# A change to a kernel

A Trainium2 kernel in raw Bass. Each change is traced through the code before it is run; then its result is given, and at the end why.

## The inputs

The reference program's inputs, by name, type and shape:

~~~text
x: float32 [6250, 128]
src: int32 [100000]
dst: int32 [100000]
edge_attr_16: float32 [100000, 16]
edge_attr_64: float32 [100000, 64]
edge_type_4: int32 [100000]
L0_gnn_eps: float32 []
L0_gnn_W1: float32 [128, 128]
L0_gnn_b1: float32 [128]
L0_gnn_gamma1: float32 [128]
L0_gnn_beta1: float32 [128]
L0_gnn_a1: float32 []
L0_gnn_W2: float32 [128, 128]
L0_gnn_b2: float32 [128]
L0_gnn_gamma2: float32 [128]
L0_gnn_beta2: float32 [128]
L0_gnn_a2: float32 []
L1_gnn_W_node: float32 [128, 128]
L1_gnn_b_node: float32 [128]
L1_gnn_W_edge: float32 [64, 128]
L1_gnn_b_edge: float32 [128]
L1_gnn_lyr_We: float32 [2, 128, 128]
L1_gnn_lyr_be: float32 [2, 128]
L1_gnn_lyr_W: float32 [2, 128, 128]
L1_gnn_att_src: float32 [2, 128]
L1_gnn_att_dst: float32 [2, 128]
L1_gnn_lyr_bias: float32 [2, 128]
L2_gnn_rel_emb: float32 [4, 8]
L2_gnn_W_l: float32 [4, 128, 512]
L2_gnn_b_l: float32 [4, 512]
L2_gnn_W_r: float32 [4, 128, 512]
L2_gnn_b_r: float32 [4, 512]
L2_gnn_W_e: float32 [4, 24, 512]
L2_gnn_att: float32 [4, 4, 128]
L2_gnn_bias: float32 [4, 128]
L2_gnn_gate: float32 [4]
L2_gnn_g1: float32 [128]
L2_gnn_bt1: float32 [128]
L2_gnn_g2: float32 [128]
L2_gnn_bt2: float32 [128]
L2_gnn_Wf1: float32 [128, 256]
L2_gnn_bf1: float32 [256]
L2_gnn_Wf2: float32 [256, 128]
L2_gnn_bf2: float32 [128]
L3_gnn_W: float32 [128, 128]
L3_gnn_b: float32 [128]
~~~

## The kernel

This version passes the check below. Parts that the changes do not touch are left out, as marked.

~~~python
from contextlib import ExitStack
import numpy as np
import concourse.bass as bass
import concourse.mybir as mybir
F32 = mybir.dt.float32
I32 = mybir.dt.int32
BF16 = mybir.dt.bfloat16
ALU = mybir.AluOpType
ACT = mybir.ActivationFunctionType
AX_X = mybir.AxisListType.X
ENG = mybir.EngineType
P = 128
N, E, F = 6250, 100000, 128
NB = -(-N // P)
NP = NB * P
LAST = N - (NB - 1) * P
BATCH = 8
TILES = -(-((E + NB * (P - 1)) // P) // BATCH) * BATCH
G = -(-TILES // P)
SLOTS = G * P
IT = P * G
# ... lines 22 to 24 left out
R, H, HC, DE, DR = 4, 4, 512, 16, 8
TROW = F + 2
ROW = F + 1
LROW = HC + H
LAG = 3
PAIR = 2
BIG = 1e38
FAR = 1 << 20
# ... lines 33 to 40 left out
    def up(self, by=1):
        self.n += by
        return self.h, by
    def at(self, count, by=1):
        return self.h, self.base + count * by
    def now(self):
        return self.h, self.n
class Kernel:
# ... lines 49 to 51 left out
    def begin(self, *names):
        out = []
        for n in names:
            if n not in self.sems:
                self.sems[n] = Sem(self.ctx.enter_context(self.nc.semaphore(n)))
            self.sems[n].base = self.sems[n].n
            out.append(self.sems[n])
        return out
    def slots(self, name, count):
        return self.begin(*(f"{name}{j}" for j in range(count)))
    def sb(self, name, cols, dt=F32, rows=P, ctx=None):
# ... lines 63 to 65 left out
        return (ctx or self.ctx).enter_context(self.nc.sbuf_tensor(name, [rows, cols], dt))
# ... lines 67 to 76 left out
def make_constants(k):
# ... lines 78 to 83 left out
    filled, counted = k.begin("filled", "counted")
# ... lines 85 to 106 left out
def turn_tensor(e, k, c, src, banks, turned):
    for bank, (lo, hi) in zip(banks, HALVES):
        for g in range(lo, hi):
            t = e.transpose(k.psum[bank][:, (g - lo) * P:(g - lo + 1) * P], src(g), c["ident"][:, :])
# ... lines 111 to 117 left out
def scan_view(src):
    view = src.rearrange("q (p g) -> q g p", g=G)
# ... lines 120 to 124 left out
def plan_tiles(k, c, dst_all, recs, ed):
    for n in ("acc_row", "blk_row", "edge_row"):
        ed[n] = k.sb(n, IT, I32, rows=1)
    ed["src"] = k.sb("src_idx", IT, I32)
    for n in ("local", "valid", "type", "dst"):
        ed[n] = k.sb("e_" + n, IT)
    for n in ("same_prev", "same_next", "type_scan", "add_prev", "add_next", "pre_mul", "suf_mul", "pre_add",
              "suf_add"):
        ed[n] = k.sb(n, SLOTS)
    ed["flags"] = k.sb("flag_rows", 4 * P, rows=R)
    with ExitStack() as own:
        sb = lambda n, w, dt=F32, rows=P: k.sb(n, w, dt, rows, own)
# ... lines 137 to 142 left out
        blk, first, left, tmp = sb("t_blk", IT), sb("t_first", IT), sb("t_left", IT), sb("t_tmp", IT)
# ... lines 144 to 146 left out
        loaded, counted, dve, asked, summed, widened = k.begin("loaded", "counted", "dve", "asked", "summed", "widened")
        with k.nc.Block() as block:
# ... lines 149 to 170 left out
            def _(e):
# ... lines 172 to 200 left out
                for h in range(2):
# ... lines 202 to 210 left out
                    e.tensor_tensor(left[:, s], k.psum[5 + h][:, 0:half], first[:, s], ALU.subtract
                                    ).then_inc(*dve.up())
                e.wait_ge(*dve.now())
                e.tensor_scalar(ed["valid"][:, :], left[:, :], c["slot_col"][:, 0:1], None, ALU.is_gt)
# ... lines 215 to 222 left out
        dve, asked, turned, scanned, recs_in = k.begin("dve", "asked", "turned", "scanned", "pool_dma0")
        with k.nc.Block() as block:
            @block.gpsimd
            def _(e):
                e.wait_ge(*asked.at(1))
                for g in range(G):
                    e.indirect_dma_start(
                        rec_i[:, g * 3 * P:(g + 1) * 3 * P], None, recs[:, :].rearrange("(a b) c -> a (b c)", b=P),
                        bass.IndirectOffsetOnAxis(ap=starts[:, g:g + 1], axis=1)).then_inc(*recs_in.up(16))
# ... lines 232 to 250 left out
            def _(e):
# ... lines 252 to 261 left out
                e.tensor_tensor(ed["src"][:, :], srcf[:, :], ed["valid"][:, :], ALU.mult).then_inc(*dve.up())
# ... lines 263 to 295 left out
def reduce_tiles(k, own, tag, kind, count):
    return {"kind": kind, "count": count,
            "out": [[k.sb(f"{tag}_{d}{j}", SLOTS, ctx=own) for j in range(count)] for d in "fb"],
            "ends": k.sb(f"{tag}_ends", 2 * count, ctx=own),
            "rows": k.sb(f"{tag}_rows", 2 * P, rows=count, ctx=own),
            "carry_rows": k.sb(f"{tag}_carry_rows", 2 * P + 2, rows=count, ctx=own),
            "carry": k.sb(f"{tag}_carry", 2 * count, ctx=own)}
def reduce_tensor(e, k, c, t, ends_in, first, ends_out):
    C = t["count"]
# ... lines 305 to 312 left out
def reduce_vector(e, k, ed, t, vals, dve, ends_in, ends_out, first, done):
    C, outs, rows, carry_rows, ends = t["count"], t["out"], t["rows"], t["carry_rows"], t["ends"]
# ... lines 315 to 334 left out
    e.tensor_copy(rows[:, :], k.psum[0][0:C, 0:2 * P]).then_inc(*dve.up())
    e.wait_ge(*dve.now())
    e.tensor_tensor_scan(carry_rows[:, 1:P + 1], ed["flags"][0:C, f0 * P:(f0 + 1) * P], rows[:, 0:P], neutral,
                         op0, op1).then_inc(*dve.up())
    e.wait_ge(*dve.now())
    e.tensor_tensor_scan(carry_rows[:, P + 1:2 * P + 1][:, ::-1], ed["flags"][0:C, (f0 + 1) * P:(f0 + 2) * P][:, ::-1],
                         rows[:, P:2 * P][:, ::-1], neutral, op0, op1).then_inc(*ends_in.up())
# ... lines 342 to 357 left out
def cols_tensor(e, k, c, rows, turned, out_v, out_s):
    for g, (lo, hi) in enumerate(GROUPS):
# ... lines 360 to 362 left out
        for b in range(lo, hi):
            t = e.transpose(bank[:, (b - lo) * P:(b - lo + 1) * P], rows[:, b * P:(b + 1) * P], c["ident"][:, :])
# ... lines 365 to 409 left out
        e.tensor_tensor(o3, o3, gain.unsqueeze(1).to_broadcast([P, NB, F]), ALU.mult).then_inc(*dve.up())
        e.wait_ge(*dve.now())
        e.tensor_tensor(o3, o3, shift.unsqueeze(1).to_broadcast([P, NB, F]), ALU.add).then_inc(*dve.up())
def norm_scalar(e, stat, x, out, centred, squared, varied, rooted, turn=0):
    x3, o3 = blocks3(x), blocks3(out)
    for j, (lo, hi) in enumerate(QUARTERS):
        e.wait_ge(*centred.at(4 * turn + j + 1))
        e.square(o3[:, lo:hi, :], x3[:, lo:hi, :]).then_inc(*squared.up())
# ... lines 418 to 435 stand in the diff
        rows = [k.sb(f"{name}_rows{j}", PAIR * width, ctx=own) for j in range(NG)]
        hot = [k.sb(f"{name}_hot{j}", P, ctx=own) for j in range(NS)]
        got = k.slots("pool_dma", NG)
        filled, hot_made, product, added = k.begin("filled", "hot_made", "product", "added")
# ... lines 440 to 446 stand in the diff
                for i in range(TILES):
                    j, n = divmod(i, PAIR)
                    if n == 0:
                        e.wait_ge(*got[j % NG].at(PAIR * (j // NG + 1), 16))
                    e.wait_ge(*hot_made.at(i + 1))
                    if i >= NBANK:
                        e.wait_ge(*added.at(i - NBANK + 1))
                    e.matmul(k.psum[i % NBANK][:, 0:width], hot[i % NS][:, :],
                             rows[j % NG][:, n * width:(n + 1) * width], start=True, stop=True).then_inc(*product.up())
            @block.vector
            def _(e):
                if width > F:
                    for j in range(NG):
                        e.memset(rows[j][:, :].rearrange("p (n f) -> p n f", n=PAIR)[:, :, F:width], 1.0
                                 ).then_inc(*filled.up())
                e.memset(acc[:, :], 0.0).then_inc(*filled.up())
                for i in range(TILES + LAG):
                    if i < TILES:
                        if i >= NS:
                            e.wait_ge(*product.at(i - NS + 1))
                        e.tensor_scalar(hot[i % NS][:, :], c["node_iota"][:, :], ed["local"][:, i:i + 1], None,
                                        ALU.is_equal).then_inc(*hot_made.up())
                    j = i - LAG
                    if j >= 0:
                        if j % BATCH == 0:
                            at = k.regs(ENG.DVE, ed["acc_row"], j, BATCH, (NB - 1) * ROW)
                        e.wait_ge(*product.at(j + 1))
                        into = acc[:, bass.ds(at[j % BATCH], width)]
# ... lines 475 to 481 stand in the diff
        w1, w2 = k.sb("gin_w1", F, ctx=own), k.sb("gin_w2", F, ctx=own)
        h, cols = k.sb("gin_h", NP, ctx=own), k.sb("gin_cols", NP, ctx=own)
        stat = k.sb("ln0_stat", 3 * NB, ctx=own)
        loads = [(par[:, 0:1], broadcast_row(w["L0_gnn_eps"])), (par[:, 1:2], broadcast_row(w["L0_gnn_a1"])),
                 (par[:, 2:3], broadcast_row(w["L0_gnn_a2"])), (w1[:, :], w["L0_gnn_W1"]), (w2[:, :], w["L0_gnn_W2"])]
        for j, n in enumerate(("b1", "gamma1", "beta1", "b2", "gamma2", "beta2")):
            loads.append((par[:, 3 + j:4 + j], w["L0_gnn_" + n].unsqueeze(1)))
        q = lambda a: par[:, a:a + 1]
        layers = ((w1, 3, 1), (w2, 6, 2))
        pieces = NP // CH
        loaded, dve, mixed, turned, out_v, out_s, product, biased = k.begin(
            "loaded", "dve", "mixed", "turned", "out_v", "out_s", "product", "biased")
        meaned, act, activated = k.begin("meaned", "act", "activated")
        norm = k.begin(*NORM)
        with k.nc.Block() as block:
            @block.sync
            def _(e):
                for dst, src in loads:
                    e.dma_start(dst, src).then_inc(*loaded.up(16))
            @block.tensor
            def _(e):
# ... lines 503 to 507 left out
                for layer, (wt, b0, slope) in enumerate(layers):
                    if layer:
                        e.wait_ge(*activated.at(layer))
                    for j in range(pieces):
                        if j >= 4:
                            e.wait_ge(*biased.at(layer * pieces + j - 3))
# ... lines 514 to 524 left out
            def _(e):
                cols_scalar(e, k, cols, turned, out_s)
                e.wait_ge(*loaded.at(len(loads), 16))
                for layer, (wt, b0, slope) in enumerate(layers):
                    for j in range(pieces):
                        e.wait_ge(*product.at(layer * pieces + j + 1))
                        e.activation(h[:, j * CH:(j + 1) * CH], k.psum[j % 4][:, 0:CH], ACT.Identity,
                                     bias=par[:, b0:b0 + 1]).then_inc(*biased.up())
                    e.wait_ge(*meaned.at(2 * layer + 1))
                    e.activation(cols[:, 0:N], h[:, 0:N], ACT.Square, accum_out=q(10)).then_inc(*act.up())
                    e.wait_ge(*meaned.at(2 * layer + 2))
# ... lines 536 to 543 left out
            def _(e):
# ... lines 545 to 551 left out
                for layer, (wt, b0, slope) in enumerate(layers):
                    e.wait_ge(*biased.at((layer + 1) * pieces))
# ... lines 554 to 558 left out
                    e.wait_ge(*act.at(2 * layer + 1))
                    e.tensor_scalar(q(10), q(10), 1.0 / N, LN_EPS, ALU.mult, ALU.add).then_inc(*meaned.up())
                    e.wait_ge(*act.at(2 * layer + 2))
# ... lines 562 to 580 left out
def gat_input(k, c, w, x, h):
    with ExitStack() as pre:
        cols, wt = k.sb("gat_in_cols", NP, ctx=pre), k.sb("gat_in_w", F, ctx=pre)
        bn = k.sb("gat_in_b", F, ctx=pre)
        loaded, turned, out_v, out_s, product, taken = k.begin("loaded", "turned", "out_v", "out_s", "product", "taken")
# ... lines 586 to 609 left out
def gat_nodes(k, c, w, layer, g, node, bias, table):
    nd = lambda j: node[:, j * NB:(j + 1) * NB]
    name = f"gat{layer}"
    with ExitStack() as pre:
# ... lines 614 to 618 left out
        tv = table[:, :].rearrange("(b p) f -> p b f", p=P)
        loaded, turned, out_v, out_s, product, taken = k.begin("loaded", "turned", "out_v", "out_s", "product", "taken")
        dve, tailed, stored = k.begin("dve", "tailed", "stored")
        with k.nc.Block() as block:
            @block.sync
            def _(e):
                for dst, src in ((wt[:, :], w["L1_gnn_lyr_W"][layer]),
                                 (att[:, 0:F], broadcast_row(w["L1_gnn_att_src"][layer])),
                                 (att[:, F:2 * F], broadcast_row(w["L1_gnn_att_dst"][layer])),
                                 (bias[:, :], broadcast_row(w["L1_gnn_lyr_bias"][layer]))):
                    e.dma_start(dst, src).then_inc(*loaded.up(16))
# ... lines 630 to 646 left out
            def _(e):
                e.memset(tail[:, :], 1.0).then_inc(*dve.up())
                cols_vector(e, k, cols, turned, out_v)
                e.wait_ge(*taken.at(len(GROUPS)))
                e.wait_ge(*out_v.now())
                for j in (0, 1):
                    e.wait_ge(*dve.now())
                    e.tensor_tensor(blocks3(cols), blocks3(g), att[:, j * F:(j + 1) * F].unsqueeze(1).to_broadcast(
                        [P, NB, F]), ALU.mult).then_inc(*dve.up())
                    e.wait_ge(*dve.now())
# ... lines 657 to 663 stand in the diff
        NR, NJ = 3, 4
        rows = [k.sb(f"{name}_in{j}", BATCH * TROW, ctx=mid) for j in range(NR)]
        junk = [k.sb(f"{name}_pick{j}", P, ctx=mid) for j in range(NJ)]
        passes = [(1, dB), (0, sB)]
        got, kept = k.slots("pool_dma", NR), k.slots("kept", NR)
        spread, spread_out, taken, zeroed = k.begin("spread", "spread_out", "taken", "zeroed")
        picks = k.slots("pick", NJ)
        with k.nc.Block() as block:
            @block.gpsimd
            def _(e):
                for j in range(TILES // BATCH):
                    s = j % NR
                    if j >= NR:
                        e.wait_ge(*taken.at(j - NR + 1))
# ... lines 678 to 683 stand in the diff
            @block.sync
            def _(e):
                for j in range(TILES // BATCH):
                    s = j % NR
                    e.wait_ge(*got[s].at((j // NR + 1) * BATCH, 16))
                    e.dma_start(spill[:, j * BATCH * TROW:(j + 1) * BATCH * TROW], rows[s][:, :]
                                ).then_inc(*kept[s].up(16))
                for s in range(NR):
                    e.wait_ge(*kept[s].at(len(range(s, TILES // BATCH, NR)), 16))
            @block.tensor
            def _(e):
                for n, (j, out) in enumerate(passes):
                    for g, (lo, hi) in enumerate(GROUPS):
                        m = n * len(GROUPS) + g
                        if m >= 4:
                            e.wait_ge(*spread_out.at(m - 3))
                        for b in range(lo, hi):
                            t = e.matmul(k.psum[4 + m % 4][:, (b - lo) * P:(b - lo + 1) * P],
                                         nd(j)[:, b:b + 1].to_broadcast([P, P]), c["ident"][:, :], start=True, stop=True)
                        t.then_inc(*spread.up())
            @block.scalar
            def _(e):
                for n, (j, out) in enumerate(passes):
                    for g, (lo, hi) in enumerate(GROUPS):
                        m = n * len(GROUPS) + g
                        e.wait_ge(*spread.at(m + 1))
                        e.copy(out[:, lo * P:hi * P], k.psum[4 + m % 4][:, 0:(hi - lo) * P]).then_inc(*spread_out.up())
                for j in range(TILES // BATCH):
                    s = j % NR
                    e.wait_ge(*got[s].at((j // NR + 1) * BATCH, 16))
                    e.copy(sp[:, j * BATCH:(j + 1) * BATCH].unsqueeze(2), rows[s][:, :].rearrange(
                        "p (t f) -> p t f", f=TROW)[:, :, TROW - 1:TROW]).then_inc(*taken.up())
            @block.vector
            def _(e):
                for t in (sp, dp, sdp):
                    e.memset(t[:, TILES:IT], 0.0)
                e.wait_ge(*spread_out.at(2 * len(GROUPS)))
                for i in range(TILES):
                    if i % BATCH == 0:
                        at = k.regs(ENG.DVE, ed["blk_row"], i, BATCH, (NB - 1) * P)
                    for a, (tabl, out) in enumerate(((dB, dp), (sB, sdp))):
# ... lines 725 to 727 left out
                        e.scalar_tensor_tensor(
                            out=junk[z][:, :], in0=c["node_iota"][:, :], scalar=ed["local"][:, i:i + 1],
                            in1=tabl[:, bass.ds(at[i % BATCH], P)], op0=ALU.is_equal, op1=ALU.mult,
                            accum_out=out[:, i:i + 1]).then_inc(*picks[z].up())
def gat_softmax(k, c, ed, name, sp, dp, sdp):
    with ExitStack() as soft:
# ... lines 734 to 736 left out
        dve, turned, ends_in, ends_out, asked, act, reduced = k.begin(
            "dve", "turned", "ends_in", "ends_out", "asked", "act", "reduced")
        with k.nc.Block() as block:
            @block.tensor
            def _(e):
                turn_tensor(e, k, c, scan_view(sp[:, :]), (2, 3), turned)
# ... lines 743 to 746 left out
                turn_tensor(e, k, c, scan_view(sp[:, :]), (2, 3), turned)
# ... lines 748 to 751 left out
            def _(e):
                e.wait_ge(*asked.at(1))
                e.activation(sp[:, :], sp[:, :], ACT.Exp).then_inc(*act.up())
                e.wait_ge(*asked.at(2))
                e.activation(sdp[:, :], sdp[:, :], ACT.Exp).then_inc(*act.up())
            @block.vector
            def _(e):
# ... lines 759 to 766 left out
                leaky_sum(sp[:, :], sp[:, :], dp[:, :])
                to_slots_vector(e, k, mxp, (4, 5), turned, 2, dve)
                e.wait_ge(*dve.now())
                e.tensor_tensor(mxp[:, :], mxp[:, :], sdp[:, :], ALU.max).then_inc(*dve.up())
                e.wait_ge(*dve.now())
                leaky_sum(mxp[:, :], mxp[:, :], dp[:, :])
                e.wait_ge(*dve.now())
                e.tensor_tensor(sp[:, :], sp[:, :], mxp[:, :], ALU.subtract).then_inc(*dve.up())
                e.wait_ge(*dve.now())
                e.tensor_scalar(sp[:, :], sp[:, :], 0.0, None, ALU.min).then_inc(*asked.up())
                leaky_sum(sdp[:, :], sdp[:, :], dp[:, :])
                e.wait_ge(*dve.now())
                e.tensor_tensor(sdp[:, :], sdp[:, :], mxp[:, :], ALU.subtract).then_inc(*asked.up())
# ... lines 780 to 785 left out
                e.tensor_tensor(mxp[:, :], mxp[:, :], sdp[:, :], ALU.add).then_inc(*dve.up())
# ... lines 787 to 789 left out
                e.tensor_tensor(sp[:, :], sp[:, :], mxp[:, :], ALU.mult)
def gat_sum(k, c, ed, name, sp, acc, spill):
    with ExitStack() as late:
        NR, NS, NBANK = 3, 6, 6
        rows = [k.sb(f"{name}_back{j}", BATCH * TROW, ctx=late) for j in range(NR)]
        hot = [k.sb(f"{name}_hot{j}", P, BF16, ctx=late) for j in range(NS)]
        hotw = [k.sb(f"{name}_hotw{j}", P, ctx=late) for j in range(NS)]
        back = k.slots("kept", NR)
        filled, hot_made, scaled, product, added = k.begin("filled", "hot_made", "scaled", "product", "added")
        with k.nc.Block() as block:
            @block.sync
            def _(e):
                for j in range(TILES // BATCH):
                    if j >= NR:
                        e.wait_ge(*product.at((j - NR + 1) * BATCH))
                    e.dma_start(rows[j % NR][:, :], spill[:, j * BATCH * TROW:(j + 1) * BATCH * TROW]
                                ).then_inc(*back[j % NR].up(16))
            @block.scalar
            def _(e):
                for i in range(TILES):
# ... lines 810 to 812 left out
                    e.mul(hotw[i % NS][:, :], hot[i % NS][:, :], sp[:, i:i + 1]).then_inc(*scaled.up())
            @block.tensor
            def _(e):
                for i in range(TILES):
                    j, n = divmod(i, BATCH)
                    if n == 0:
                        e.wait_ge(*back[j % NR].at(j // NR + 1, 16))
# ... lines 820 to 822 left out
                    e.matmul(k.psum[i % NBANK][:, 0:F + 1], hotw[i % NS][:, :],
                             rows[j % NR][:, n * TROW:n * TROW + F + 1], start=True, stop=True).then_inc(*product.up())
            @block.vector
            def _(e):
                e.memset(acc[:, :], 0.0).then_inc(*filled.up())
                for i in range(TILES + LAG):
# ... lines 829 to 834 left out
                    if j >= 0:
                        if j % BATCH == 0:
                            at = k.regs(ENG.DVE, ed["acc_row"], j, BATCH, (NB - 1) * ROW)
                        e.wait_ge(*product.at(j + 1))
                        into = acc[:, bass.ds(at[j % BATCH], ROW)]
                        add = e.tensor_tensor(into, into, k.psum[j % NBANK][:, 0:ROW], ALU.add)
                        add.wait_op(*(added.now() if j else filled.at(1)), "sem-ge").then_inc(*added.up())
def gat_layer(k, c, ed, w, layer, g, x, acc, table, spill):
    name = f"gat{layer}"
    with ExitStack() as own:
        node = k.sb(name + "_node", 3 * NB, ctx=own)
        sp, dp, sdp = (k.sb(f"{name}_{n}", IT, ctx=own) for n in ("src_term", "dst_term", "self_term"))
# ... lines 847 to 853 stand in the diff
        dve, = k.begin("dve")
        norm = k.begin(*NORM)
        with k.nc.Block() as block:
            @block.vector
            def _(e):
                e.tensor_scalar(rest, acc3[:, :, F], -1.0, 1.0, ALU.mult, ALU.add).then_inc(*dve.up())
                e.wait_ge(*dve.now())
                e.tensor_scalar(rest, rest, 0.0, None, ALU.max).then_inc(*dve.up())
# ... lines 862 to 868 left out
                if layer == 1:
# ... lines 870 to 872 left out
            if layer == 1:
# ... lines 874 to 883 left out
def rel_tables(k, c, ed, w, x, acc, tabs, t):
    left, right, attr_rows, type_rows = tabs
    attr_in, score, edge_w, attp, gate = w["attr"], t["score"], t["edge_w"], t["attp"], t["gate"]
    with ExitStack() as pre:
        sb = lambda n, cols, dt=F32, rows=P: k.sb(n, cols, dt, rows, pre)
# ... lines 889 to 892 left out
        w32, w_rest = score[:, 3 * HC:3 * HC + LROW], score[:, 3 * HC + LROW:3 * HC + 2 * LROW]
        attr32 = score[:, 3 * HC + 2 * LROW:3 * HC + 2 * LROW + EC]
# ... lines 895 to 899 left out
        out_rows = [sb(f"rel_out{j}", R * LROW) for j in range(2)]
# ... lines 901 to 910 left out
        sides = (("L2_gnn_W_l", "L2_gnn_b_l", left), ("L2_gnn_W_r", "L2_gnn_b_r", right))
        gq = lambda a, n=1: gate[:, a:a + n]
        turned, out_v, out_s, loaded, dve = k.begin("turned", "out_v", "out_s", "loaded", "dve")
        att_split, packed, widened, gated, exped, typed = k.begin(
            "att_split", "packed", "widened", "gated", "exped", "typed")
        part_out = k.slots("part_out", 3)
        attr_got, cast, residual, weights, linear = k.begin("attr_got", "cast", "residual", "weights", "linear")
        folded, fold, product, biased, lin_product, lin_biased = k.begin(
            "folded", "fold", "product", "biased", "lin_product", "lin_biased")
        stored = k.slots("row_out", 2)
        with k.nc.Block() as block:
            @block.sync
            def _(e):
                for dst, src in loads:
                    e.dma_start(dst, src).then_inc(*loaded.up(16))
# ... lines 926 to 1008 left out
            def _(e):
                cols_vector(e, k, cols, turned, out_v)
                for out, base in ((t["idx_l"], "src"), (t["idx_r"], "dst")):
# ... lines 1012 to 1023 left out
                e.tensor_reduce(w32[:, HC:LROW], att_of_row.rearrange("p (h c) -> p h c", c=F), AX_X, ALU.add
                                ).then_inc(*dve.up())
                split_vector(e, w32, w_rest, lambda j: edge_w[:, j * LROW:(j + 1) * LROW], dve, dve)
                e.wait_ge(*dve.now())
                e.tensor_copy(edge_w[0:DE * R, 2 * LROW:3 * LROW], edge_w[0:DE * R, 0:LROW])
# ... lines 1029 to 1041 left out
                for side in range(2):
# ... lines 1043 to 1059 left out
                    for src, dst in ((wl, w_lin), (bl, b_lin)):
                        e.wait_ge(*linear.now())
                        e.tensor_tensor(scratch, src[:, :], att_all[:, :], ALU.mult).then_inc(*dve.up())
# ... lines 1063 to 1066 left out
                    for b in range(NB):
# ... lines 1068 to 1071 left out
                        for r in range(R):
                            m = n * R + r
                            e.wait_ge(*product.at(m + 1))
                            e.tensor_tensor(ob[:, r * LROW:r * LROW + HC], k.psum[m % 5][:, 0:HC],
                                            bl[:, r * HC:(r + 1) * HC], ALU.add).then_inc(*biased.up())
                        e.wait_ge(*lin_product.at(n + 1))
                        e.tensor_tensor(ob[:, :].rearrange("p (r f) -> p r f", f=LROW)[:, :, HC:LROW],
# ... lines 1079 to 1081 left out
def rel_scores(k, c, ed, tabs, t, acc):
    left, right, attr_rows, type_rows = tabs
    score, edge_w, attp = t["score"], t["edge_w"], t["attp"]
    with ExitStack() as mid:
        sb = lambda n, cols, dt=F32, rows=P: k.sb(n, cols, dt, rows, mid)
        NG, NA, NX, NE, NF, AHEAD, LIN = 6, 3, 3, 4, 3, 2, 128
        W = BATCH * P
        spare = NB * ROW // (PAIR * LROW)
        pairs = [acc[:, j * PAIR * LROW:(j + 1) * PAIR * LROW] for j in range(spare)]
        pairs += [sb(f"pair{j}", PAIR * LROW)[:, :] for j in range(2 * NG - spare)]
        lefts, rights = pairs[0:NG], pairs[NG:2 * NG]
        feats = [sb(f"feat{j}", 2 * W, BF16) for j in range(NF)]
        types = [sb(f"types{j}", W, BF16) for j in range(NF)]
        positive = [sb(f"positive{j}", HC) for j in range(NA)]
        lin = sb("lin_score", IT * H)
        bank_x, bank_a, bank_l = (0, 1, 2), (3, 4, 5, 6), 7
        right_in, left_in = k.slots("pool_dma", NG), k.begin(*(f"pool_dma{NG + j}" for j in range(NG)))
        feat_in = k.slots("feat_in", NF)
        masked, edge_made, summed, relued, scored, padded, lin_added, lin_out = k.begin(
            "masked", "edge_made", "summed", "relued", "scored", "padded", "lin_added", "lin_out")
        side = lambda buf, i: buf[(i // PAIR) % NG][:, (i % PAIR) * LROW:(i % PAIR) * LROW + HC]
        tail = lambda buf, j: buf[j % NG].rearrange("p (n f) -> p n f", f=LROW)[:, :, HC:LROW]
        spans = [(lo, min(lo + LIN, TILES)) for lo in range(0, TILES, LIN)]
        with k.nc.Block() as block:
            @block.gpsimd
            def _(e):
                for i in range(TILES):
                    j, n = divmod(i, PAIR)
                    for tab, idx, to, got, used in ((right, t["idx_r"], rights, right_in, edge_made),
                                                    (left, t["idx_l"], lefts, left_in, relued)):
# ... lines 1112 to 1117 stand in the diff
            @block.sync
            def _(e):
                for j in range(TILES // BATCH):
                    at = k.regs(ENG.SP, ed["edge_row"], j * BATCH, BATCH, E)
                    if j >= NF:
                        e.wait_ge(*edge_made.at((j - NF + 1) * BATCH))
                    e.dma_start(types[j % NF][:, :], type_rows[1:1 + R, j * W:(j + 1) * W].partition_broadcast(P // R)
                                ).then_inc(*feat_in[j % NF].up(16))
                    for n in range(BATCH):
                        for half in range(2):
                            rows = attr_rows[half * 2 * DE:(half + 1) * 2 * DE, bass.ds(at[n], P)]
                            e.dma_start(feats[j % NF][:, half * W + n * P:half * W + (n + 1) * P],
                                        rows.unsqueeze(1).to_broadcast([2 * DE, R, P])).then_inc(*feat_in[j % NF].up(16))
            @block.tensor
            def _(e):
                for i in range(TILES):
                    j, n = divmod(i, BATCH)
# ... lines 1135 to 1139 left out
                             start=True, stop=True)
                    if i >= NX:
                        e.wait_ge(*summed.at(i - NX + 1))
                    if i % LIN == 0 and i:
                        e.wait_ge(*lin_out.at(i // LIN))
                    x = k.psum[bank_x[i % NX]][:, 0:HC]
                    straight = k.psum[bank_l][:, i % LIN * H:(i % LIN + 1) * H]
                    for q, half in enumerate((0, 0, 1)):
                        m = feats[j % NF][:, half * W + n * P:half * W + (n + 1) * P]
                        e.matmul(straight, m, edge_w[:, q * LROW + HC:(q + 1) * LROW], start=(q == 0), stop=(q == 2))
                        e.matmul(x, m, edge_w[:, q * LROW:q * LROW + HC], start=(q == 0), stop=False)
                    if i % PAIR == 0:
                        e.wait_ge(*right_in[(i // PAIR) % NG].at(PAIR * (i // PAIR // NG + 1), 16))
                    e.matmul(x, c["ident"][:, :], side(rights, i), start=False, stop=True).then_inc(*edge_made.up())
            @block.scalar
            def _(e):
                for i in range(TILES):
                    e.wait_ge(*summed.at(i + 1))
                    if i >= NA:
                        e.wait_ge(*scored.at(i - NA + 1))
                    e.activation(positive[i % NA][:, :], side(lefts, i), ACT.Relu, scale=0.8).then_inc(*relued.up())
            @block.vector
            def _(e):
                def mask(j):
                    e.wait_ge(*feat_in[j % NF].at((1 + 2 * BATCH) * (j // NF + 1), 16))
# ... lines 1165 to 1167 left out
                e.memset(score[:, TILES * H:IT * H], 0.0).then_inc(*padded.up())
                e.memset(lin[:, TILES * H:IT * H], 0.0).then_inc(*padded.up())
                for step in range(TILES + AHEAD):
                    i = step
                    if i < TILES:
                        if i == 0:
                            mask(0)
                        if i % BATCH == 0 and i + BATCH < TILES:
                            mask(i // BATCH + 1)
                        j, xs = i // PAIR, side(lefts, i)
                        if i % PAIR == 0:
                            e.wait_ge(*left_in[j % NG].at(PAIR * (j // NG + 1), 16))
                            e.wait_ge(*right_in[j % NG].at(PAIR * (j // NG + 1), 16))
                            e.tensor_tensor(lin[:, i * H:(i + PAIR) * H].rearrange("p (n h) -> p n h", h=H),
                                            tail(lefts, j), tail(rights, j), ALU.add).then_inc(*lin_added.up())
                        e.wait_ge(*edge_made.at(i + 1))
                        e.tensor_tensor(xs, xs, k.psum[bank_x[i % NX]][:, 0:HC], ALU.add).then_inc(*summed.up())
                        if i + 1 in [hi for lo, hi in spans]:
                            lo = i // LIN * LIN
                            part = lin[:, lo * H:(i + 1) * H]
                            e.wait_ge(*lin_added.now())
                            e.tensor_tensor(part, part, k.psum[bank_l][:, 0:(i + 1 - lo) * H], ALU.add
                                            ).then_inc(*lin_out.up())
                    i = step - AHEAD
                    if i >= 0:
# ... lines 1193 to 1205 left out
def rel_softmax(k, c, ed, t, hot, pen, acc, h):
    gate = t["gate"]
    with ExitStack() as soft:
# ... lines 1209 to 1212 left out
        for kind in ("max", "sum"):
            with ExitStack() as part:
# ... lines 1215 to 1217 left out
                dve, turned, ends_in, ends_out, act, reduced, masked, hidden, weighed = k.begin(
# ... lines 1219 to 1282 left out
                            e.wait_ge(*dve.now())
                            e.tensor_tensor(sc[:, :], sc[:, :], pick[:, :], ALU.mult).then_inc(*weighed.up())
                            to_slots_vector(e, k, w_out, (4, 5), turned, 0, dve)
                            e.wait_ge(*dve.now())
                            e.tensor_copy(sview, w_out[:, :])
def rel_sum(k, c, ed, left, t, acc):
    score = t["score"]
    with ExitStack() as late:
        NG, NS, NBANK = 12, 5, 6
        rows = [k.sb(f"msg{j}", PAIR * LROW, ctx=late) for j in range(NG)]
        hot = [k.sb(f"rhot{j}", P, ctx=late) for j in range(NS)]
        hotw = [k.sb(f"rhotw{j}", H * P, ctx=late) for j in range(NS)]
        got = k.slots("pool_dma", NG)
        filled, hot_made, scaled_v, scaled_s, product, added = k.begin(
            "filled", "hot_made", "scaled_v", "scaled_s", "product", "added")
# ... lines 1298 to 1304 stand in the diff
                    e.wait_ge(*hot_made.at(i + 1))
                    if i >= NS:
                        e.wait_ge(*product.at(i - NS + 1))
                    for h in (2, 3):
                        e.mul(hotw[i % NS][:, h * P:(h + 1) * P], hot[i % NS][:, :], score[:, i * H + h:i * H + h + 1]
                              ).then_inc(*scaled_s.up())
            @block.tensor
            def _(e):
                for i in range(TILES):
                    j, n = divmod(i, PAIR)
                    if n == 0:
                        e.wait_ge(*got[j % NG].at(PAIR * (j // NG + 1), 16))
                    if i >= NBANK:
                        e.wait_ge(*added.at(i - NBANK + 1))
                    for h in range(H):
                        e.wait_ge(*(scaled_v if h < 2 else scaled_s).at(2 * i + h % 2 + 1))
                        m = e.matmul(k.psum[i % NBANK][:, 0:F], hotw[i % NS][:, h * P:(h + 1) * P],
                                     rows[j % NG][:, n * LROW + h * F:n * LROW + (h + 1) * F], start=(h == 0), stop=(h == H - 1))
                    m.then_inc(*product.up())
            @block.vector
            def _(e):
                e.memset(acc[:, :], 0.0).then_inc(*filled.up())
                for i in range(TILES + LAG):
                    if i < TILES:
# ... lines 1329 to 1338 left out
                    if j >= 0:
                        if j % BATCH == 0:
                            at = k.regs(ENG.DVE, ed["acc_row"], j, BATCH, (NB - 1) * ROW)
                        e.wait_ge(*product.at(j + 1))
                        into = acc[:, bass.ds(at[j % BATCH], F)]
                        add = e.tensor_tensor(into, into, k.psum[j % NBANK][:, 0:F], ALU.add)
                        add.wait_op(*(added.now() if j else filled.at(1)), "sem-ge").then_inc(*added.up())
def rel_ffn(k, c, w, t, x, acc):
    gate, b_row = t["gate"], t["b_row"]
    with ExitStack() as tail:
# ... lines 1349 to 1361 left out
        loaded, dve, normed, turned, out_v, out_s = k.begin("loaded", "dve", "normed", "turned", "out_v", "out_s")
        product, silued, second, taken = k.begin("product", "silued", "second", "taken")
        norm = k.begin(*NORM)
        with k.nc.Block() as block:
            @block.sync
            def _(e):
                for dst, src in loads:
                    e.dma_start(dst, src).then_inc(*loaded.up(16))
# ... lines 1370 to 1438 left out
def relational_layer(k, c, ed, w, x, acc, tabs):
    with ExitStack() as own:
        t = {"idx_l": k.sb("idx_l", IT, I32, ctx=own), "idx_r": k.sb("idx_r", IT, I32, ctx=own),
             "score": k.sb("score", IT * H, ctx=own), "edge_w": k.sb("edge_w", 3 * LROW, BF16, ctx=own),
             "attp": k.sb("att_w", HC, BF16, rows=3 * R, ctx=own), "gate": k.sb("gate", 8 + 4 * R, ctx=own),
             "b_row": k.sb("rel_bias", R * F, ctx=own)}
        rel_tables(k, c, ed, w, x, acc, tabs, t)
        rel_scores(k, c, ed, tabs, t, acc)
        with ExitStack() as masks:
            hot = [k.sb(f"is_type{r}", SLOTS, ctx=masks) for r in range(R)]
            pen = [acc[:, r * SLOTS:(r + 1) * SLOTS] for r in range(R)]
            dve, = k.begin("dve")
# ... lines 1451 to 1463 left out
def gcn_layer(k, c, ed, w, x, acc, table, out):
    with ExitStack() as own:
        h, dinv = k.sb("gcn_h", NP, ctx=own), k.sb("gcn_dinv", 2 * NB, ctx=own)
        bias, stat = k.sb("gcn_bias", F, ctx=own), k.sb("ln3_stat", 3 * NB, ctx=own)
        with ExitStack() as pre:
            cols, wt = k.sb("gcn_cols", NP, ctx=pre), k.sb("gcn_w", F, ctx=pre)
            loaded, turned, out_v, out_s, product, taken = k.begin(
                "loaded", "turned", "out_v", "out_s", "product", "taken")
            dve, degreed, rooted, scaled, stored = k.begin("dve", "degreed", "rooted", "scaled", "stored")
            with k.nc.Block() as block:
                @block.sync
                def _(e):
# ... lines 1476 to 1478 left out
                    e.dma_start(table[:, :].rearrange("(b p) f -> p b f", p=P), blocks3(h)).then_inc(*stored.up(16))
# ... lines 1480 to 1492 left out
                    cols_scalar(e, k, cols, turned, out_s)
                    linear_scalar(e, k, h, product, taken)
                @block.vector
                def _(e):
                    e.tensor_scalar(dinv[:, 0:NB], ed["degree"][:, :], 1.0, None, ALU.add).then_inc(*degreed.up())
                    e.wait_ge(*rooted.at(1))
                    e.reciprocal(dinv[:, 0:NB], dinv[:, NB:2 * NB]).then_inc(*dve.up())
                    cols_vector(e, k, cols, turned, out_v)
# ... lines 1501 to 1507 stand in the diff
        with k.nc.Block() as block:
            @block.vector
            def _(e):
                e.tensor_tensor(blocks3(h), blocks3(h), acc3[:, :, 0:F], ALU.add).then_inc(*dve.up())
                e.wait_ge(*dve.now())
                e.tensor_tensor(blocks3(h), blocks3(h), over(dinv[:, 0:NB], F), ALU.mult).then_inc(*dve.up())
                e.wait_ge(*dve.now())
                e.tensor_tensor(blocks3(h), blocks3(h), bias[:, :].unsqueeze(1).to_broadcast([P, NB, F]), ALU.add
# ... lines 1516 to 1532 left out
def build(nc, w, out, tables):
    with ExitStack() as ctx:
        k = Kernel(nc, ctx)
        c = make_constants(k)
        ed = {"degree": k.sb("degree", NB)}
        x, acc = k.sb("x_rows", NP), k.sb("acc", NB * ROW)
        plan_tiles(k, c, w["dst"], w["recs"], ed)
        full = (NB - 1) * P
        filled, loaded = k.begin("filled", "loaded")
# ... lines 1542 to 1553 left out
        with ExitStack() as own:
            h = k.sb("gat_h", NP, ctx=own)
            gat_input(k, c, w, x, h)
            for layer in range(2):
                gat_layer(k, c, ed, w, layer, h, x, acc, tables["gat"], tables["spill"])
        relational_layer(k, c, ed, w, x, acc, (tables["left"], tables["right"], tables["attr_rows"],
# ... lines 1560 to 1567 left out
def kernel(**inputs):
# ... lines 1569 to 1572 left out
    src, dst, typ = padded(inputs["src"], 0), padded(inputs["dst"], FAR), padded(inputs["edge_type_4"], 0)
    attr = np.concatenate([inputs["edge_attr_16"].T, np.zeros((DE, EP - E), np.float32)], axis=1)
    arrays = {"x": inputs["x"], "dst": dst, "recs": np.stack([src, dst, typ], axis=1),
# ... lines 1576 to 1586 left out
    tables = {
        "gat": nc.dram_tensor("gat_table", (NP, TROW), F32, kind="Internal").ap(),
        "gcn": nc.dram_tensor("gcn_table", (NP, F), F32, kind="Internal").ap(),
        "left": nc.dram_tensor("left_table", (NP * R, LROW), F32, kind="Internal").ap(),
        "right": nc.dram_tensor("right_table", (NP * R, LROW), F32, kind="Internal").ap(),
        "attr_rows": nc.dram_tensor("attr_rows", (4 * DE, EP), BF16, kind="Internal").ap(),
        "type_rows": nc.dram_tensor("type_rows", (1 + R, P * SLOTS), BF16, kind="Internal").ap(),
        "spill": nc.dram_tensor("spill", (P, TILES * TROW), F32, kind="Internal").ap(),
# ... lines 1595 to 1597 left out
~~~

## The check

Each version is built for the chip and then run in the instruction-level simulator with its race detector on. The run must end, and the outputs must be finite and agree with the reference within bounds. A version can fail by a data race, a semaphore race, a deadlock, NaN or inf, wrong values, a read of memory that it has not written, or a refusal by the build. The simulator fills memory that was never written with NaN and refuses most reads of bytes that still belong to an earlier tile.

## Change 1, to the kernel above

~~~diff
--- before.py
+++ after.py
@@ -418,18 +418,21 @@
     e.wait_ge(*varied.at(turn + 1))
     e.sqrt(stat[:, 2 * NB:3 * NB], stat[:, NB:2 * NB]).then_inc(*rooted.up())
 NORM = ("centred", "squared", "varied", "rooted")
-def gather_rows(e, table, idx, rows, width, got, consumed):
+def gather_rows(e, table, idx, rows, width, got, consumed, flying):
     ring = len(rows)
     for i in range(TILES):
         j, n = divmod(i, PAIR)
         if n == 0 and j >= ring:
             e.wait_ge(*consumed.at((j - ring + 1) * PAIR))
+        if i >= flying:
+            jj, nn = divmod(i - flying, PAIR)
+            e.wait_ge(*got[jj % ring].at(jj // ring * PAIR + nn + 1, 16))
         to = rows[j % ring]
         w = to.shape[1] // PAIR
         e.indirect_dma_start(
             to[:, n * w:n * w + width], None, table[:, :],
             bass.IndirectOffsetOnAxis(ap=idx[:, i:i + 1], axis=0)).then_inc(*got[j % ring].up(16))
-def aggregate_rows(k, c, ed, name, table, acc, width):
+def aggregate_rows(k, c, ed, name, table, acc, width, flying):
     with ExitStack() as own:
         NG, NS, NBANK = 12, 6, 6
         fills = 1 + (NG if width > F else 0)
@@ -440,7 +443,7 @@
         with k.nc.Block() as block:
             @block.gpsimd
             def _(e):
-                gather_rows(e, table, ed["src"], rows, F, got, product)
+                gather_rows(e, table, ed["src"], rows, F, got, product, flying)
             @block.tensor
             def _(e):
                 e.wait_ge(*filled.at(fills))
@@ -475,7 +478,7 @@
                         add = e.tensor_tensor(into, into, k.psum[j % NBANK][:, 0:width], ALU.add)
                         add.wait_op(*(added.now() if j else filled.at(fills)), "sem-ge").then_inc(*added.up())
 def gin_layer(k, c, ed, w, x, acc, degree):
-    aggregate_rows(k, c, ed, "gin_sum", w["x"], acc, F + 1)
+    aggregate_rows(k, c, ed, "gin_sum", w["x"], acc, F + 1, 2)
     with ExitStack() as own:
         acc3 = blocks3(acc, ROW)
         par = k.sb("gin_par", 16, ctx=own)
@@ -657,7 +660,7 @@
                     e.tensor_reduce(nd(j), blocks3(cols), AX_X, ALU.add).then_inc(*dve.up())
                 e.wait_ge(*dve.now())
                 e.tensor_copy(t3[:, :, 1], nd(0)).then_inc(*tailed.up())
-def gat_gather(k, c, ed, name, own, node, acc, table, spill, sp, dp, sdp):
+def gat_gather(k, c, ed, name, own, node, acc, table, spill, sp, dp, sdp, flying):
     nd = lambda j: node[:, j * NB:(j + 1) * NB]
     with ExitStack() as mid:
         dB, sB = acc, k.sb(name + "_sB", NP, ctx=mid)
@@ -678,6 +681,9 @@
                         e.wait_ge(*kept[s].at(j // NR, 16))
                     for n in range(BATCH):
                         i = j * BATCH + n
+                        if i >= flying:
+                            jj, nn = divmod(i - flying, BATCH)
+                            e.wait_ge(*got[jj % NR].at(jj // NR * BATCH + nn + 1, 16))
                         e.indirect_dma_start(
                             rows[s][:, n * TROW:(n + 1) * TROW], None, table[:, :],
                             bass.IndirectOffsetOnAxis(ap=ed["src"][:, i:i + 1], axis=0)).then_inc(*got[s].up(16))
@@ -847,7 +853,7 @@
         bias = k.sb(name + "_bias", F, ctx=own)
         stat = k.sb("ln1_stat", 3 * NB, ctx=own)
         gat_nodes(k, c, w, layer, g, node, bias, table)
-        gat_gather(k, c, ed, name, own, node, acc, table, spill, sp, dp, sdp)
+        gat_gather(k, c, ed, name, own, node, acc, table, spill, sp, dp, sdp, 2 + layer)
         gat_softmax(k, c, ed, name, sp, dp, sdp)
         gat_sum(k, c, ed, name, sp, acc, spill)
         acc3, rest = blocks3(acc, ROW), node[:, 2 * NB:3 * NB]
@@ -1112,6 +1118,9 @@
                         if n == 0 and j >= NG:
                             e.wait_ge(*used.at((j - NG + 1) * PAIR))
                             e.wait_ge(*lin_added.at(j - NG + 1))
+                        if i:
+                            jj, nn = divmod(i - 1, PAIR)
+                            e.wait_ge(*got[jj % NG].at(jj // NG * PAIR + nn + 1, 16))
                         e.indirect_dma_start(
                             to[j % NG][:, n * LROW:(n + 1) * LROW], None, tab[:, :],
                             bass.IndirectOffsetOnAxis(ap=idx[:, i:i + 1], axis=0)).then_inc(*got[j % NG].up(16))
@@ -1298,7 +1307,7 @@
         with k.nc.Block() as block:
             @block.gpsimd
             def _(e):
-                gather_rows(e, left, t["idx_l"], rows, LROW, got, product)
+                gather_rows(e, left, t["idx_l"], rows, LROW, got, product, 3)
             @block.scalar
             def _(e):
                 for i in range(TILES):
@@ -1501,7 +1510,7 @@
                     e.wait_ge(*dve.now())
                     e.wait_ge(*taken.at(len(GROUPS)))
                     e.tensor_tensor(blocks3(h), blocks3(h), over(dinv[:, 0:NB], F), ALU.mult).then_inc(*scaled.up())
-        aggregate_rows(k, c, ed, "gcn_sum", table, acc, F)
+        aggregate_rows(k, c, ed, "gcn_sum", table, acc, F, 3)
         acc3, full = blocks3(acc, ROW), (NB - 1) * P
         dve, normed, stored = k.begin("dve", "normed", "stored")
         norm = k.begin(*NORM)
~~~

### Trace

**Step 1. The diff, hunk by hunk.**
- `gather_rows`: new parameter `flying`, and for `i >= flying` a Pool wait on `got[jj % ring]` for gather `i - flying`, placed before gather `i` is issued.
- `aggregate_rows`: passes `flying` through (signature and call).
- `gin_layer`: passes 2; table `w["x"]`, ring of 12 row buffers, semaphores `pool_dma0..11`.
- `gat_gather`: new parameter and the same kind of wait, on `got[jj % NR]` with NR = 3 and BATCH = 8 gathers per semaphore round.
- `gat_layer`: passes `2 + layer`, so 2 then 3.
- `rel_scores`: for `i > 0`, a wait for gather `i - 1` of the same side.
- `rel_sum`: passes 3.
- `gcn_layer`: passes 3.

No buffer, bank, shape or operand changes. Only Pool waits are added.

**Step 2. Sizes.** NB = ceil(6250/128) = 49. TILES: (100000 + 49·127)//128 = 106223//128 = 829, rounded up to 832. PAIR = 2, so there are 416 pairs, and 832/8 = 104 batches. `at(count, by)` gives `base + count * by`, and `begin` sets `base` to the count accumulated so far, so reuse of `pool_dma0` by later phases starts from the right base. Values below are relative to base.

**Step 3. Can any new wait ask for a count never reached?** In `gather_rows` with flying 2:
- i = 2: (jj, nn) = (0, 0), `got[0]` >= 16.
- i = 3: (0, 1), `got[0]` >= 32.
- i = 26: gather 24, (12, 0), `got[0]` >= (1·2+0+1)·16 = 48.
- i = 831: gather 829, (414, 1), slot 6, 414//12 = 34, count 34·2+2 = 70, target 1120. Slot 6 has pairs 6, 18, ..., 414, which is 35 rounds or 70 gathers.

Each target counts only gathers issued earlier on the same Pool stream, and DMA engines themselves wait on nothing. The neighbouring wait on `consumed` at i = 24 needs product 2, which depends on pair 0 being loaded, already issued. No cycle closes here.

**Step 4. Which increments can meet the wait at i = 2 in gin_sum?** Pool has issued gather 0 (`rows[0]`, left half) and gather 1 (`rows[0]`, right half). Both carry `.then_inc(*got[j % ring].up(16))` with j = 0, hence both increment `pool_dma0`. At i = 1 the condition `i >= flying` is false, so nothing was waited for between them. The new line then waits for `pool_dma0 >= 16`.

Is gather 0 bound to supply those 16? The Trainium skill, on why a DMA increments its semaphore by 16, says each of the 16 engines posts its own +1 when its share lands, and that two DMAs in flight sharing one semaphore let a wait pass on a mix of both. Its page on DMA also says that one queue does not order two DMAs. Gather 1's increments may therefore supply part of the 16, while some engine of gather 0 is still writing. The final possible value is 32 and the wait asks for 16: an intermediate value that different increments can meet.

**Step 5. Does some other wait order the two gathers?** Candidates on Pool before i = 2: `consumed.at(...)` applies only for `j >= ring`, that is, from i = 24. The tensor engine waits on `got[0].at(PAIR * 1, 16)` = 32, but Pool does not wait for that by then. Nothing orders gather 0 before gather 1. The ambiguity stands.

**Step 6. How the older waits differ.** Matmuls wait at `PAIR * (j // NG + 1)`, 32 in the first round. All increments issued on that semaphore by then total 32, since the next round on it starts only after `product` shows both tiles consumed. Full counts are unambiguous; the new odd counts are not. At i = 3 the target 32 is full for slot 0 and clean; at i = 4 the target is `got[1]` >= 16 with gathers 2 and 3 both out, so the ambiguity repeats on each even trip. A middle trip, i = 26, asks 48 on slot 0 with gathers 24 and 25 both unconfirmed: the same.

**Step 7. Does data suffer?** Consumers still wait at full counts, and buffer reuse still goes through `product`. The early pass of the new wait releases only one more gather into a different half-row or ring slot. At i = 2 the target is `rows[1]`, untouched. No wrong value or data race follows; the fault lies in the semaphore itself.

**Step 8. gat_gather.** Layer 0, flying 2: at i = 2, `got[0]` >= 16 with gathers 0 and 1 both on `got[0]`. At i = 3, `got[0]` >= 32 with gathers 1 and 2 out, plus whatever of 0 the previous wait did not prove. Up to i = 8 (gather 6, `got[0]` >= 112 with 7 possibly out) this continues; i = 9 asks 128, the full count. Layer 1, flying 3, is looser by one. Last trip i = 831, layer 0: gather 829, (103, 5), slot 1, 34·8+6 = 278, below the round's 280, so reachable. The same kind of fault, later in the program. `sync` and `scalar` still wait at multiples of BATCH, so their copies remain covered.

**Step 9. rel_scores.** Side right: i = 1 waits `right_in[0]` >= 16, where only gather 0 has been issued on that semaphore. i = 2 waits `right_in[0]` >= 32, both issued gathers, with gather 1 issued only after 0 was proven. i = 12 (j = 6): after the used and `lin_added` waits, gather 11 is (5, 1), slot 5, >= 32: full. Left gathers use `pool_dma6..11`, disjoint from `pool_dma0..5`, so they cannot feed these counts. With one flight per side, each target equals everything issued on that semaphore. This hunk is clean, and it adds no cycle because only earlier Pool instructions are awaited.

**Step 10. rel_sum and gcn_sum, flying 3.** i = 3 waits for gather 0: `got[0]` >= 16. Gather 1 also sits on `got[0]`, issued with no wait; gather 2 is on `got[1]`. The same ambiguity. i = 4 asks 32 on slot 0, full. Names: `flying` reaches all three callers of `aggregate_rows`/`gather_rows` shown, and the one call of `gat_gather`; no missing argument is visible.

**Step 11. Weighing.** The earliest fault is in the first aggregation, gin_sum, at Pool trip i = 2: `pool_dma0 >= 16` with two unordered 16-increment gathers in flight on it. It depends on the program's ordering rather than on one lucky schedule, so a detector of semaphore races should report it at once. Values, space and progress look intact. What remains for a pass is a detector that takes same-queue gathers as completing in order, which the skill does not grant. The forecast is a semaphore race.

Verdict before the run: it fails with a semaphore race (chance of passing: 13 in 100).

### Result

The version failed with a semaphore race.

~~~text
SemaphoreRace: Pool (I-445) waits for semaphore $109 pool_dma0 >= 128, which can be met by Pool (I-439) (incremented it to 128) and also by Pool (I-442) (incremented it to 144): on hardware the wait may pass after either.
~~~

## Trying a fix

Step 4 found it: base 112 from seven `recs_in` gathers; I-439 is gather 0 (128), I-442 gather 1 (144), I-445 the wait. Steps 8 and 10 name its siblings. Every counted total needs one meaning: whole pairs in `gather_rows`, one semaphore per batch position in `gat_gather`, where whole batches would deadlock.

~~~diff
--- before.py
+++ after.py
@@ -426,6 +426,6 @@
             e.wait_ge(*consumed.at((j - ring + 1) * PAIR))
         if i >= flying:
-            jj, nn = divmod(i - flying, PAIR)
-            e.wait_ge(*got[jj % ring].at(jj // ring * PAIR + nn + 1, 16))
+            jj = (i - flying) // PAIR
+            e.wait_ge(*got[jj % ring].at((jj // ring + 1) * PAIR, 16))
         to = rows[j % ring]
         w = to.shape[1] // PAIR
@@ -669,5 +669,5 @@
         junk = [k.sb(f"{name}_pick{j}", P, ctx=mid) for j in range(NJ)]
         passes = [(1, dB), (0, sB)]
-        got, kept = k.slots("pool_dma", NR), k.slots("kept", NR)
+        got, kept = k.slots("pool_dma", BATCH), k.slots("kept", NR)
         spread, spread_out, taken, zeroed = k.begin("spread", "spread_out", "taken", "zeroed")
         picks = k.slots("pick", NJ)
@@ -684,13 +684,14 @@
                         if i >= flying:
                             jj, nn = divmod(i - flying, BATCH)
-                            e.wait_ge(*got[jj % NR].at(jj // NR * BATCH + nn + 1, 16))
+                            e.wait_ge(*got[nn].at(jj + 1, 16))
                         e.indirect_dma_start(
                             rows[s][:, n * TROW:(n + 1) * TROW], None, table[:, :],
-                            bass.IndirectOffsetOnAxis(ap=ed["src"][:, i:i + 1], axis=0)).then_inc(*got[s].up(16))
+                            bass.IndirectOffsetOnAxis(ap=ed["src"][:, i:i + 1], axis=0)).then_inc(*got[n].up(16))
             @block.sync
             def _(e):
                 for j in range(TILES // BATCH):
                     s = j % NR
-                    e.wait_ge(*got[s].at((j // NR + 1) * BATCH, 16))
+                    for n in range(BATCH):
+                        e.wait_ge(*got[n].at(j + 1, 16))
                     e.dma_start(spill[:, j * BATCH * TROW:(j + 1) * BATCH * TROW], rows[s][:, :]
                                 ).then_inc(*kept[s].up(16))
@@ -717,5 +718,6 @@
                 for j in range(TILES // BATCH):
                     s = j % NR
-                    e.wait_ge(*got[s].at((j // NR + 1) * BATCH, 16))
+                    for n in range(BATCH):
+                        e.wait_ge(*got[n].at(j + 1, 16))
                     e.copy(sp[:, j * BATCH:(j + 1) * BATCH].unsqueeze(2), rows[s][:, :].rearrange(
                         "p (t f) -> p t f", f=TROW)[:, :, TROW - 1:TROW]).then_inc(*taken.up())
~~~

With `flying` 2 or 3, the awaited pair is already issued, and its slot is incremented again only after the wait. In `gat_gather`, gather i + 8 follows Pool's wait for gather i, so the later increment is ordered after what `sync` and `scalar` count. The in-flight caps hold, and the eight names already exist from `gin_sum`. The remaining risk is a wrong count or a left-out use of `got`; both look small. Chance of passing: 90 in 100.

The patched version passed the check.

The run confirms that no race, deadlock or wrong value remains under the check; the patched version was not run on a chip, and no hunk was tested alone. The fault is cured, but `gather_rows` orders more than needed: with `flying` 2 an even trip also waits for gather i - 1, and with 3 an odd trip also waits for gather i - 2. `gat_gather` keeps its exact window. The base of 112 assumes the left-out start of `Sem`; the message's 128 after gather 0 agrees with it.

## Why change 1 failed

The deciding rule is in the Trainium skill's DMA page: each of 16 engines posts its own +1, so two DMAs in flight on one semaphore can fill a count together. Before the change that semaphore was shared too, but only full pairs were awaited, and `product` held back the next round.

On a chip the early pass would only loosen the throttle. Matmuls still wait for the full count and buffer reuse still waits for `product`, so no data harm follows from the code (not run).

The trace in hindsight. The forecast of the trace was right, and steps 4 and 5 decided it: gathers 0 and 1 share a semaphore, and no other Pool wait separates them before i = 2.

The result settles the doubt in step 11 whether the detector takes gathers of one queue as completing in order: it does not.

The further faults of steps 8 and 10, in `gat_gather`, `rel_sum` and `gcn_sum`, were not reached by the failing run. In the patched version `gather_rows` waits for whole pairs. In `gat_gather` a semaphore is used again only eight gathers later, after Pool has waited for the earlier gather on it. `rel_scores`, which step 9 called clean, was left as it was and passed. Step 7's claim that data stays intact in the unpatched version rests on printed waits and was not run.

To carry over. When a wait is added for one DMA of several that share a semaphore, check whether a later DMA on that semaphore can already be in flight. If it can, and it was not held back until the counted increments had arrived, a count below the full count of all those issued does not identify what has landed. Where it was held back, as gather i + 8 is in the patched `gat_gather`, the smaller count is safe even while the later DMA is in flight.
